# Splitting the x store and load DMAs of the gathered embeddings into one transfer per 32-partition quadrant, with the semaphore counts rescaled

A Trainium2 kernel in raw Bass, reviewed for correctness before it was run.

## The reference

~~~python
import numpy as np
import jax
import jax.numpy as jnp
def _softmax(x, axis=-1):
    return jax.nn.softmax(x, axis=axis)
def _gelu(x):
    return jax.nn.gelu(x, approximate=True)
def _silu(x):
    return jax.nn.silu(x)
def _sigmoid(x):
    return jax.nn.sigmoid(x)
def _layernorm(x, axis=-1, eps=1e-05):
    m = jnp.mean(x, axis=axis, keepdims=True)
    v = jnp.var(x, axis=axis, keepdims=True)
    return (x - m) / jnp.sqrt(v + eps)
def _scatter_add(tgt, idx, src, axis=0):
    return tgt.at[idx].add(src)
def _segment_sum(src, seg, n):
    return jax.ops.segment_sum(src, seg, n)
kernel_name = 'mk_dlrm_tower_d1_rec_r8_9929d6'
def setup_inputs(seed: int=0):
    np.random.seed(seed)
    _w = jnp.asarray
    def _rec_inputs():
        import jax
        import jax.numpy as jnp
        _tk = jax.random.key(seed)
        dense_ctx = jax.random.normal(jax.random.fold_in(_tk, 190), (1024, 16), jnp.float32)
        ids = jnp.stack([jax.random.randint(jax.random.fold_in(_tk, 200 + f), (1024,), 0, v, jnp.int32) for f, v in enumerate([12500, 1250, 125000, 12500, 12500, 12500, 1000, 125000, 125000, 12500, 1000, 1000, 1000, 1000, 1000, 1250, 125000, 1250, 1000, 125000, 125000, 125000, 1000, 1250, 1250, 12500, 1250, 1250, 1000, 1000, 1000, 1250])], axis=1)
        tbl_0 = 0.05 * jax.random.normal(jax.random.fold_in(_tk, 500 + 0), (12500, 32), jnp.float32)
        tbl_1 = 0.05 * jax.random.normal(jax.random.fold_in(_tk, 500 + 1), (1250, 32), jnp.float32)
        tbl_2 = 0.05 * jax.random.normal(jax.random.fold_in(_tk, 500 + 2), (125000, 32), jnp.float32)
        tbl_3 = 0.05 * jax.random.normal(jax.random.fold_in(_tk, 500 + 3), (12500, 32), jnp.float32)
        tbl_4 = 0.05 * jax.random.normal(jax.random.fold_in(_tk, 500 + 4), (12500, 32), jnp.float32)
        tbl_5 = 0.05 * jax.random.normal(jax.random.fold_in(_tk, 500 + 5), (12500, 32), jnp.float32)
        tbl_6 = 0.05 * jax.random.normal(jax.random.fold_in(_tk, 500 + 6), (1000, 32), jnp.float32)
        tbl_7 = 0.05 * jax.random.normal(jax.random.fold_in(_tk, 500 + 7), (125000, 32), jnp.float32)
        tbl_8 = 0.05 * jax.random.normal(jax.random.fold_in(_tk, 500 + 8), (125000, 32), jnp.float32)
        tbl_9 = 0.05 * jax.random.normal(jax.random.fold_in(_tk, 500 + 9), (12500, 32), jnp.float32)
        tbl_10 = 0.05 * jax.random.normal(jax.random.fold_in(_tk, 500 + 10), (1000, 32), jnp.float32)
        tbl_11 = 0.05 * jax.random.normal(jax.random.fold_in(_tk, 500 + 11), (1000, 32), jnp.float32)
        tbl_12 = 0.05 * jax.random.normal(jax.random.fold_in(_tk, 500 + 12), (1000, 32), jnp.float32)
        tbl_13 = 0.05 * jax.random.normal(jax.random.fold_in(_tk, 500 + 13), (1000, 32), jnp.float32)
        tbl_14 = 0.05 * jax.random.normal(jax.random.fold_in(_tk, 500 + 14), (1000, 32), jnp.float32)
        tbl_15 = 0.05 * jax.random.normal(jax.random.fold_in(_tk, 500 + 15), (1250, 32), jnp.float32)
        tbl_16 = 0.05 * jax.random.normal(jax.random.fold_in(_tk, 500 + 16), (125000, 32), jnp.float32)
        tbl_17 = 0.05 * jax.random.normal(jax.random.fold_in(_tk, 500 + 17), (1250, 32), jnp.float32)
        tbl_18 = 0.05 * jax.random.normal(jax.random.fold_in(_tk, 500 + 18), (1000, 32), jnp.float32)
        tbl_19 = 0.05 * jax.random.normal(jax.random.fold_in(_tk, 500 + 19), (125000, 32), jnp.float32)
        tbl_20 = 0.05 * jax.random.normal(jax.random.fold_in(_tk, 500 + 20), (125000, 32), jnp.float32)
        tbl_21 = 0.05 * jax.random.normal(jax.random.fold_in(_tk, 500 + 21), (125000, 32), jnp.float32)
        tbl_22 = 0.05 * jax.random.normal(jax.random.fold_in(_tk, 500 + 22), (1000, 32), jnp.float32)
        tbl_23 = 0.05 * jax.random.normal(jax.random.fold_in(_tk, 500 + 23), (1250, 32), jnp.float32)
        tbl_24 = 0.05 * jax.random.normal(jax.random.fold_in(_tk, 500 + 24), (1250, 32), jnp.float32)
        tbl_25 = 0.05 * jax.random.normal(jax.random.fold_in(_tk, 500 + 25), (12500, 32), jnp.float32)
        tbl_26 = 0.05 * jax.random.normal(jax.random.fold_in(_tk, 500 + 26), (1250, 32), jnp.float32)
        tbl_27 = 0.05 * jax.random.normal(jax.random.fold_in(_tk, 500 + 27), (1250, 32), jnp.float32)
        tbl_28 = 0.05 * jax.random.normal(jax.random.fold_in(_tk, 500 + 28), (1000, 32), jnp.float32)
        tbl_29 = 0.05 * jax.random.normal(jax.random.fold_in(_tk, 500 + 29), (1000, 32), jnp.float32)
        tbl_30 = 0.05 * jax.random.normal(jax.random.fold_in(_tk, 500 + 30), (1000, 32), jnp.float32)
        tbl_31 = 0.05 * jax.random.normal(jax.random.fold_in(_tk, 500 + 31), (1250, 32), jnp.float32)
        _rk = jax.random.fold_in(_tk, 7)
        W_top1 = 0.0830455 * jax.random.normal(jax.random.fold_in(_tk, 801), (145, 512), jnp.float32)
        W_top2 = 0.0441942 * jax.random.normal(jax.random.fold_in(_tk, 802), (512, 256), jnp.float32)
        W_top3 = 0.0625 * jax.random.normal(jax.random.fold_in(_tk, 803), (256, 1), jnp.float32)
        b_top1 = jnp.zeros((512,), jnp.float32)
        b_top2 = jnp.zeros((256,), jnp.float32)
        return (dense_ctx, ids, tbl_0, tbl_1, tbl_2, tbl_3, tbl_4, tbl_5, tbl_6, tbl_7, tbl_8, tbl_9, tbl_10, tbl_11, tbl_12, tbl_13, tbl_14, tbl_15, tbl_16, tbl_17, tbl_18, tbl_19, tbl_20, tbl_21, tbl_22, tbl_23, tbl_24, tbl_25, tbl_26, tbl_27, tbl_28, tbl_29, tbl_30, tbl_31, W_top1, b_top1, W_top2, b_top2, W_top3)
    dense_ctx, ids, tbl_0, tbl_1, tbl_2, tbl_3, tbl_4, tbl_5, tbl_6, tbl_7, tbl_8, tbl_9, tbl_10, tbl_11, tbl_12, tbl_13, tbl_14, tbl_15, tbl_16, tbl_17, tbl_18, tbl_19, tbl_20, tbl_21, tbl_22, tbl_23, tbl_24, tbl_25, tbl_26, tbl_27, tbl_28, tbl_29, tbl_30, tbl_31, W_top1, b_top1, W_top2, b_top2, W_top3 = _rec_inputs()
    def _L0_rec_setup():
        import jax, jax.numpy as jnp
        import numpy as np
        def _cin(x, Ws, bs):
            B, F, D = x.shape
            h = x
            directs = []
            n_layers = len(Ws)
            for i, (W, b) in enumerate(zip(Ws, bs)):
                O = W.shape[0]
                H = h.shape[1]
                z = jnp.einsum('bhd,bmd,ohm->bod', h, x, W.reshape(O, H, F))
                z = jax.nn.relu(z + b[None, :, None])
                if i < n_layers - 1:
                    half = O // 2
                    h, direct = (z[:, :half, :], z[:, half:, :])
                else:
                    direct = z
                directs.append(direct)
            out = jnp.concatenate(directs, axis=1)
            return jnp.sum(out, axis=-1)
        key = jax.random.key(seed)
        ks = jax.random.split(key, 4)
        B, F, D = (256, 32, 32)
        x = jax.random.normal(ks[0], (B, F, D), dtype=jnp.float32)
        W0 = jax.random.normal(ks[1], (128, 32 * F), dtype=jnp.float32) * 0.05
        W1 = jax.random.normal(ks[2], (128, 64 * F), dtype=jnp.float32) * 0.05
        W2 = jax.random.normal(ks[3], (1, 64 * F), dtype=jnp.float32) * 0.05
        return {'x': x, 'W0': W0, 'b0': jnp.zeros((128,), jnp.float32), 'W1': W1, 'b1': jnp.zeros((128,), jnp.float32), 'W2': W2, 'b2': jnp.zeros((1,), jnp.float32)}
    _L0_rec_all = _L0_rec_setup()
    _L0_rec_in = {k: v for k, v in _L0_rec_all.items() if k in ('W0', 'b0', 'W1', 'b1', 'W2', 'b2')}
    del _L0_rec_all
    return {'dense_ctx': dense_ctx, 'ids': ids, 'tbl_0': tbl_0, 'tbl_1': tbl_1, 'tbl_2': tbl_2, 'tbl_3': tbl_3, 'tbl_4': tbl_4, 'tbl_5': tbl_5, 'tbl_6': tbl_6, 'tbl_7': tbl_7, 'tbl_8': tbl_8, 'tbl_9': tbl_9, 'tbl_10': tbl_10, 'tbl_11': tbl_11, 'tbl_12': tbl_12, 'tbl_13': tbl_13, 'tbl_14': tbl_14, 'tbl_15': tbl_15, 'tbl_16': tbl_16, 'tbl_17': tbl_17, 'tbl_18': tbl_18, 'tbl_19': tbl_19, 'tbl_20': tbl_20, 'tbl_21': tbl_21, 'tbl_22': tbl_22, 'tbl_23': tbl_23, 'tbl_24': tbl_24, 'tbl_25': tbl_25, 'tbl_26': tbl_26, 'tbl_27': tbl_27, 'tbl_28': tbl_28, 'tbl_29': tbl_29, 'tbl_30': tbl_30, 'tbl_31': tbl_31, 'W_top1': W_top1, 'b_top1': b_top1, 'W_top2': W_top2, 'b_top2': b_top2, 'W_top3': W_top3, 'L0_rec_W0': _L0_rec_in['W0'], 'L0_rec_b0': _L0_rec_in['b0'], 'L0_rec_W1': _L0_rec_in['W1'], 'L0_rec_b1': _L0_rec_in['b1'], 'L0_rec_W2': _L0_rec_in['W2'], 'L0_rec_b2': _L0_rec_in['b2']}
def reference(dense_ctx, ids, tbl_0, tbl_1, tbl_2, tbl_3, tbl_4, tbl_5, tbl_6, tbl_7, tbl_8, tbl_9, tbl_10, tbl_11, tbl_12, tbl_13, tbl_14, tbl_15, tbl_16, tbl_17, tbl_18, tbl_19, tbl_20, tbl_21, tbl_22, tbl_23, tbl_24, tbl_25, tbl_26, tbl_27, tbl_28, tbl_29, tbl_30, tbl_31, W_top1, b_top1, W_top2, b_top2, W_top3, L0_rec_W0, L0_rec_b0, L0_rec_W1, L0_rec_b1, L0_rec_W2, L0_rec_b2):
    import jax
    import jax.numpy as jnp
    def _L0_rec_ref(x, W0, b0, W1, b1, W2, b2):
        import jax, jax.numpy as jnp
        import numpy as np
        def _cin(x, Ws, bs):
            B, F, D = x.shape
            h = x
            directs = []
            n_layers = len(Ws)
            for i, (W, b) in enumerate(zip(Ws, bs)):
                O = W.shape[0]
                H = h.shape[1]
                z = jnp.einsum('bhd,bmd,ohm->bod', h, x, W.reshape(O, H, F))
                z = jax.nn.relu(z + b[None, :, None])
                if i < n_layers - 1:
                    half = O // 2
                    h, direct = (z[:, :half, :], z[:, half:, :])
                else:
                    direct = z
                directs.append(direct)
            out = jnp.concatenate(directs, axis=1)
            return jnp.sum(out, axis=-1)
        return _cin(x, (W0, W1, W2), (b0, b1, b2))
    e = jnp.stack([tbl_0[ids[:, 0]], tbl_1[ids[:, 1]], tbl_2[ids[:, 2]], tbl_3[ids[:, 3]], tbl_4[ids[:, 4]], tbl_5[ids[:, 5]], tbl_6[ids[:, 6]], tbl_7[ids[:, 7]], tbl_8[ids[:, 8]], tbl_9[ids[:, 9]], tbl_10[ids[:, 10]], tbl_11[ids[:, 11]], tbl_12[ids[:, 12]], tbl_13[ids[:, 13]], tbl_14[ids[:, 14]], tbl_15[ids[:, 15]], tbl_16[ids[:, 16]], tbl_17[ids[:, 17]], tbl_18[ids[:, 18]], tbl_19[ids[:, 19]], tbl_20[ids[:, 20]], tbl_21[ids[:, 21]], tbl_22[ids[:, 22]], tbl_23[ids[:, 23]], tbl_24[ids[:, 24]], tbl_25[ids[:, 25]], tbl_26[ids[:, 26]], tbl_27[ids[:, 27]], tbl_28[ids[:, 28]], tbl_29[ids[:, 29]], tbl_30[ids[:, 30]], tbl_31[ids[:, 31]]], axis=1)
    z = _L0_rec_ref(e, L0_rec_W0, L0_rec_b0, L0_rec_W1, L0_rec_b1, L0_rec_W2, L0_rec_b2)
    z = z.reshape(z.shape[0], -1)
    h = jnp.concatenate([z, dense_ctx], axis=1)
    h = jnp.maximum(h @ W_top1 + b_top1, 0.0)
    h = jnp.maximum(h @ W_top2 + b_top2, 0.0)
    y = h @ W_top3
    return y
_drawn_inputs = setup_inputs
def setup_inputs(seed=0):
    import zlib
    import numpy as np
    out = dict(_drawn_inputs(seed))
    spreads = {'b_top1': (0.0, 2.0),
     'b_top2': (0.0, 0.447),
     'L0_rec_b0': (0.0, 0.1),
     'L0_rec_b1': (0.0, 0.1)}
    factors = {'tbl_0': 8.0,
     'tbl_1': 8.0,
     'tbl_2': 8.0,
     'tbl_3': 8.0,
     'tbl_4': 8.0,
     'tbl_5': 8.0,
     'tbl_6': 8.0,
     'tbl_7': 8.0,
     'tbl_8': 8.0,
     'tbl_9': 8.0,
     'tbl_10': 8.0,
     'tbl_11': 8.0,
     'tbl_12': 8.0,
     'tbl_13': 8.0,
     'tbl_14': 8.0,
     'tbl_15': 8.0,
     'tbl_16': 8.0,
     'tbl_17': 8.0,
     'tbl_18': 8.0,
     'tbl_19': 8.0,
     'tbl_20': 8.0,
     'tbl_21': 8.0,
     'tbl_22': 8.0,
     'tbl_23': 8.0,
     'tbl_24': 8.0,
     'tbl_25': 8.0,
     'tbl_26': 8.0,
     'tbl_27': 8.0,
     'tbl_28': 8.0,
     'tbl_29': 8.0,
     'tbl_30': 8.0,
     'tbl_31': 8.0,
     'L0_rec_W0': 8.0,
     'L0_rec_W1': 3.63,
     'L0_rec_W2': 8.0,
     'dense_ctx': 3.712}
    for name, (base, spread) in spreads.items():
        noise = np.random.default_rng([zlib.crc32(name.encode()), seed]).standard_normal(out[name].shape)
        drawn = base * np.exp(spread * noise) if base else spread * noise
        out[name] = jnp.asarray(drawn.astype(out[name].dtype))
    for name, factor in factors.items():
        out[name] = (out[name] * factor).astype(out[name].dtype)
    return out
~~~

## The kernel before

This version passed the check below.

~~~python
from contextlib import ExitStack
import concourse.bass as bass
from concourse import mybir
F32 = mybir.dt.float32
F32R = mybir.dt.float32r
I32 = mybir.dt.int32
ALU = mybir.AluOpType
ACT = mybir.ActivationFunctionType
AX_X = mybir.AxisListType.X
P = 128
BANK = 512
BATCH, FIELDS, DIM = 1024, 32, 32
HID = 64
CHUNK = 1024
ROWS = CHUNK // DIM
CHUNKS = BATCH * DIM // CHUNK
QUADS = P // FIELDS
PART = CHUNK // QUADS
GATHERS = PART // DIM
ROLLS = 4
H_ROLL = 16
UNROLL = 4
PAIR = 2
PAIRS0 = ROLLS // PAIR
PAIRS1 = ROLLS
RING = 3
SPLIT_RING = 2
DENSE = 16
TOP1, TOP2 = 512, 256
M1, M2 = TOP1 // P, TOP2 // P
BATCH_HALVES = BATCH // BANK
def x_shift(quad, b):
    return ROLLS * quad + b
def first0(c):
    return (c - 1) * (PAIRS0 + PAIRS1) + PAIRS0 if not isinstance(c, int) or c > 0 else 0
def first1(c):
    return c * (PAIRS0 + PAIRS1) + PAIRS0 + (0 if is_last(c) else PAIRS0)
def slot0(c):
    return first0(c) % RING if isinstance(c, int) else first0(1) % RING
def slot1(c):
    return first1(c) % RING if isinstance(c, int) else first1(1) % RING
def is_last(c):
    return isinstance(c, int) and c == CHUNKS - 1
def is_first(c):
    return isinstance(c, int) and c == 0
def not_first(c, n=1):
    return not isinstance(c, int) or c >= n
def y_partition(j):
    return FIELDS * j
assert (PAIRS0 + PAIRS1) % RING == 0 and PAIRS1 % SPLIT_RING == 0
def build_tower(nc, gather_ids, row_base, table, w0, w0_swapped, w1_whole, w1_split, w2, b0, b1, b2,
                dense_t, wt1a, wt1b, bt1, wt2, bt2, wt3, out):
    with ExitStack() as ctx:
        def sb(name, shape, dt=F32):
            return ctx.enter_context(nc.sbuf_tensor(name, shape, dt))
        def psum(name, cols):
            return ctx.enter_context(nc.psum_tensor(name, [P, cols], F32))
        def sem(name):
            return ctx.enter_context(nc.semaphore(name))
        x_dram = nc.dram_tensor("x_dram", [CHUNKS, 2, FIELDS, CHUNK], F32).ap()
        w0_sb = sb("w0_sb", [P, ROLLS, P])
        w16_sb = sb("w16_sb", [P, QUADS, P], F32R)
        w1_sb = sb("w1_sb", [P, PAIRS1 * PAIR, P])
        w1_hi = sb("w1_hi", [P, PAIRS1 * PAIR, P], F32R)
        w1_lo = sb("w1_lo", [P, PAIRS1 * PAIR, P], F32R)
        w2_sb = sb("w2_sb", [P, QUADS, HID])
        b0_sb = sb("b0_sb", [P, 1])
        b1_sb = sb("b1_sb", [P, 1])
        b2_sb = sb("b2_sb", [P, 1])
        half_ones = sb("half_ones", [P, FIELDS])
        wt1a_sb = sb("wt1a_sb", [P, TOP1])
        wt1b_sb = sb("wt1b_sb", [P, TOP1])
        wt2_sb = sb("wt2_sb", [P, M1, TOP2])
        wt3_sb = sb("wt3_sb", [P, M2])
        bt1_sb = sb("bt1_sb", [P, M1])
        bt2_sb = sb("bt2_sb", [P, M2])
        ids_sb = sb("ids_sb", [P, CHUNKS * GATHERS], I32)
        base_sb = sb("base_sb", [P, UNROLL * GATHERS], I32)
        rows_sb = sb("rows_sb", [P, UNROLL * GATHERS], I32)
        table_warm = sb("table_warm", [P, 1])
        gathered = sb("gathered", [P, UNROLL, PART])
        x_part = sb("x_part", [P, 2, PART])
        x_part16 = sb("x_part16", [P, 2, PART])
        x_base = sb("x_base", [P, 2, CHUNK])
        x_roll = sb("x_roll", [P, 2, ROLLS, CHUNK])
        h_roll = sb("h_roll", [P, 2, ROLLS, CHUNK])
        raw16 = sb("raw16", [P, PART])
        hi16 = sb("hi16", [P, PART], F32R)
        lo16 = sb("lo16", [P, PART], F32R)
        prod = sb("prod", [P, RING, PAIR, CHUNK])
        raw = sb("raw", [P, PAIR, CHUNK])
        prod_hi = sb("prod_hi", [P, SPLIT_RING, PAIR, CHUNK], F32R)
        prod_lo = sb("prod_lo", [P, SPLIT_RING, PAIR, CHUNK], F32R)
        direct = sb("direct", [P, 2, CHUNK])
        h2 = sb("h2", [P, 2, BANK])
        h2v = sb("h2v", [P, UNROLL, BANK])
        z2_sb = sb("z2_sb", [P, BANK])
        z2_sum = sb("z2_sum", [P, CHUNKS // UNROLL * (BANK // DIM)])
        top_a = sb("top_a", [P, BATCH])
        top_b = sb("top_b", [P, BATCH])
        w0_swap = h2v[:, 0, :].rearrange("p (t n) -> p t n", n=P)
        w16_raw = h2v[:, 1, :].rearrange("p (t n) -> p t n", n=P)
        w1_raw = h2v[:, 2:4, :].rearrange("p a (t n) -> p (a t) n", n=P)
        w16_swap = z2_sb[:, :].rearrange("p (t n) -> p t n", n=P)
        w16_rest = h2[:, 0, :].rearrange("p (t n) -> p t n", n=P)
        mlp1 = h_roll[:, 0, :, :]
        mlp1_hi = prod_hi[:, :, :, :].rearrange("p s k n -> p (s k) n")
        mlp1_lo = prod_lo[:, :, :, :].rearrange("p s k n -> p (s k) n")
        wt2_hi = w1_hi[:, :, :].rearrange("p t n -> p (t n)").rearrange("p (k n) -> p k n", n=TOP2)
        wt2_lo = w1_lo[:, :, :].rearrange("p t n -> p (t n)").rearrange("p (k n) -> p k n", n=TOP2)
        mlp2 = x_roll[:, 0, 0:M2, :]
        y_sb = direct[:, 0, 0:BANK]
        z0_ps = psum("z0_ps", CHUNK)
        z1_ps = psum("z1_ps", CHUNK)
        v_ps = psum("v_ps", BANK)
        z2_ps = psum("z2_ps", BANK)
        mlp_ps = psum("mlp_ps", 2 * BANK)
        mlp_banks = [t[:, k * BANK:(k + 1) * BANK] for t in (z0_ps, mlp_ps, z1_ps) for k in range(2)]
        ids_loaded = sem("ids_loaded")
        rows_made = sem("rows_made")
        gather_done = [sem(f"gather_done{u}") for u in range(UNROLL)]
        x_stored = [sem(f"x_stored{s}") for s in range(2)]
        x_base_loaded = [sem(f"x_base_loaded{s}") for s in range(2)]
        x_part_loaded = [sem(f"x_part_loaded{s}") for s in range(2)]
        x_roll_loaded = [[sem(f"x_roll_loaded{s}_{b}") for b in range(ROLLS)] for s in range(2)]
        w0_loaded = sem("w0_loaded")
        w1_loaded = sem("w1_loaded")
        biases_loaded = sem("biases_loaded")
        mlp_loaded = sem("mlp_loaded")
        w16_loaded = sem("w16_loaded")
        w0_ready = sem("w0_ready")
        w16_summed = sem("w16_summed")
        w16_hi_ready = sem("w16_hi_ready")
        w16_rest_ready = sem("w16_rest_ready")
        w16_rest_placed = sem("w16_rest_placed")
        w16_ready = sem("w16_ready")
        w1_hi_ready = sem("w1_hi_ready")
        w1_ready = sem("w1_ready")
        ones_zeroed = sem("ones_zeroed")
        ones_ready = sem("ones_ready")
        top_b_zeroed = sem("top_b_zeroed")
        raw16_ready = sem("raw16_ready")
        hi16_ready = sem("hi16_ready")
        lo16_ready = sem("lo16_ready")
        pairs16_used = sem("pairs16_used")
        first_tile_ready = sem("first_tile_ready")
        prod_ready = sem("prod_ready")
        prod_used = sem("prod_used")
        raw_ready = sem("raw_ready")
        hi_ready = sem("hi_ready")
        lo_ready = sem("lo_ready")
        split_used = sem("split_used")
        v_done = sem("v_done")
        z2_done = sem("z2_done")
        h1_ready = sem("h1_ready")
        h1_rolled = [[sem(f"h1_rolled{s}_{a}") for a in range(1, ROLLS)] for s in range(2)]
        direct0_ready = sem("direct0_ready")
        direct1_ready = sem("direct1_ready")
        h2_ready = sem("h2_ready")
        h2v_ready = sem("h2v_ready")
        direct_summed = sem("direct_summed")
        z2_relu = sem("z2_relu")
        z2_summed = sem("z2_summed")
        z2_row = [sem(f"z2_row{j}") for j in range(BATCH_HALVES)]
        mlp_done = sem("mlp_done")
        mlp_relu = sem("mlp_relu")
        mlp1_rounded = sem("mlp1_rounded")
        mlp1_split = sem("mlp1_split")
        wt2_hi_ready = sem("wt2_hi_ready")
        wt2_ready = sem("wt2_ready")
        y_ready = [sem(f"y_ready{j}") for j in range(BATCH_HALVES)]
        y_stored = sem("y_stored")
        def wait(eng, s, value):
            if not isinstance(value, int) or value > 0:
                eng.wait_ge(s, value)
        def settled(eng, value):
            return value if isinstance(value, int) else eng.snap(eng.to_reg(value))
        def over_chunks(eng, step):
            groups = CHUNKS // UNROLL
            for u in range(UNROLL):
                step(u, u, 0)
            with eng.Fori(1, groups - 1) as group:
                for u in range(UNROLL):
                    step(group * UNROLL + u, u, group)
            for u in range(UNROLL):
                step((groups - 1) * UNROLL + u, u, groups - 1)
        def row_of_z2(eng, j, u, h):
            groups = CHUNKS // UNROLL // BATCH_HALVES
            rows = BANK // DIM
            row = top_b[0:1, :].rearrange("p (g u h r) -> p u h g r", u=UNROLL, h=2, r=rows)
            sums = z2_sum[FIELDS * u + h:FIELDS * u + h + 1, :].rearrange("p (g r) -> p g r", r=rows)
            eng.dma_start(row[:, u, h, j * groups:(j + 1) * groups, :], sums[:, j * groups:(j + 1) * groups, :]
                          ).then_inc(z2_row[j], 16)
        block = ctx.enter_context(nc.Block())
        @block.gpsimd
        def _(pool):
            nc.gpsimd.memset(half_ones[:, :], 0.0).then_inc(ones_zeroed, 1)
            pool.wait_ge(ones_zeroed, 1)
            nc.gpsimd.memset(half_ones[0:HID, 0:1], 1.0).then_inc(ones_ready, 1)
            nc.gpsimd.memset(half_ones[HID:P, 1:2], 1.0).then_inc(ones_ready, 1)
            pool.wait_ge(ids_loaded, 32)
            pool.wait_ge(ones_ready, 2)
            def gather_group(group):
                cols = UNROLL * GATHERS
                made = settled(pool, group + 1)
                for u in range(UNROLL):
                    wait(pool, gather_done[u], 16 * GATHERS * group)
                    if not isinstance(group, int):
                        pool.wait_ge(x_stored[u % 2], 16 * (group * UNROLL + u - UNROLL - u % 2 + 2))
                nc.gpsimd.tensor_tensor(rows_sb[:, :], ids_sb[:, bass.ds(group * cols, cols)], base_sb[:, :],
                                        ALU.add).then_inc(rows_made, 1)
                pool.wait_ge(ids_loaded, 32)
                pool.wait_ge(rows_made, made)
                for u in range(UNROLL):
                    for g in range(GATHERS):
                        col = u * GATHERS + g
                        nc.gpsimd.indirect_dma_start(
                            gathered[:, u, g * DIM:(g + 1) * DIM], None, table,
                            bass.IndirectOffsetOnAxis(ap=rows_sb[:, col:col + 1], axis=0),
                        ).then_inc(gather_done[u], 16)
            gather_group(0)
            with pool.Fori(1, CHUNKS // UNROLL) as group:
                gather_group(group)
        @block.sync
        def _(sp):
            def store_x(c, u, group):
                at = c * (2 * FIELDS * CHUNK)
                sp.wait_ge(gather_done[u], (group + 1) * (16 * GATHERS))
                for copy in range(2):
                    to = bass.AP(x_dram.tensor, at + copy * (FIELDS * CHUNK),
                                 [[PART, QUADS], [CHUNK, FIELDS], [1, PART]])
                    sp.dma_start(to, gathered[:, u, :]).then_inc(x_stored[u % 2], 16)
            def load_x(c, u):
                s = u % 2
                at = c * (2 * FIELDS * CHUNK)
                reuses = not_first(c, 2)
                stored = settled(sp, 16 * (c - s + 2))
                if reuses:
                    before = settled(sp, c - 1)
                    products0_before = settled(sp, first0(c - 2) + PAIRS0)
                    products1_before = [settled(sp, first1(c - 2) + b + 1) for b in range(ROLLS)]
                sp.wait_ge(x_stored[s], stored)
                if reuses:
                    sp.wait_ge(prod_ready, products0_before)
                sp.dma_start(x_base[:, s, :], bass.AP(x_dram.tensor, at, [[0, QUADS], [CHUNK, FIELDS], [1, CHUNK]])
                             ).then_inc(x_base_loaded[s], 16)
                for b in range(ROLLS):
                    if reuses:
                        sp.wait_ge(prod_ready, products1_before[b])
                        if b == 0 and is_first(c - 2):
                            sp.wait_ge(raw_ready, 1)
                    src = bass.AP(x_dram.tensor, at + x_shift(0, b) * CHUNK,
                                  [[x_shift(1, 0) * CHUNK, QUADS], [CHUNK, FIELDS], [1, CHUNK]])
                    sp.dma_start(x_roll[:, s, b, :], src).then_inc(x_roll_loaded[s][b], 16)
                if reuses:
                    sp.wait_ge(v_done, before)
                    sp.wait_ge(raw16_ready, before)
                sp.dma_start(x_part[:, s, :], bass.AP(x_dram.tensor, at,
                                                      [[PART, QUADS], [CHUNK, FIELDS], [1, PART]])
                             ).then_inc(x_part_loaded[s], 16)
                sp.dma_start(x_part16[:, s, :], bass.AP(x_dram.tensor, at + FIELDS // 2 * CHUNK,
                                                        [[PART, QUADS], [CHUNK, FIELDS], [1, PART]])
                             ).then_inc(x_part_loaded[s], 16)
            def step(c, u, group):
                store_x(c, u, group)
                load_x(c, u)
            sp.dma_start(ids_sb[:, :], gather_ids).then_inc(ids_loaded, 16)
            over_chunks(sp, step)
            sp.wait_ge(top_b_zeroed, 1)
            for j in range(BATCH_HALVES):
                sp.wait_ge(z2_summed, CHUNKS // UNROLL // BATCH_HALVES * (j + 1))
                for u in range(UNROLL):
                    for h in range(2):
                        if j < BATCH_HALVES - 1 or h == 1:
                            row_of_z2(sp, j, u, h)
        @block.vector
        def _(dve):
            nc.vector.memset(top_b[:, :], 0.0).then_inc(top_b_zeroed, 1)
            dve.wait_ge(w0_loaded, 32)
            nc.vector.tensor_tensor(w0_sb[:, :, :], w0_sb[:, :, :], w0_swap, ALU.add).then_inc(w0_ready, 1)
            dve.wait_ge(w16_loaded, 32)
            nc.vector.tensor_tensor(w16_raw, w16_raw, w16_swap, ALU.add).then_inc(w16_summed, 1)
            dve.wait_ge(w16_summed, 1)
            nc.vector.tensor_copy(w16_sb[:, :, :], w16_raw).then_inc(w16_hi_ready, 1)
            dve.wait_ge(w16_hi_ready, 1)
            nc.vector.tensor_tensor(w16_rest, w16_raw, w16_sb[:, :, :], ALU.subtract).then_inc(w16_rest_ready, 1)
            def twice(ap):
                return ap.unsqueeze(1).to_broadcast([P, PAIR, CHUNK])
            def whole(n, slot, in0, in1):
                wait(dve, prod_used, n - RING + 1)
                nc.vector.tensor_tensor(prod[:, slot % RING, :, :], in0, in1, ALU.mult).then_inc(prod_ready, 1)
            def products0(c, u):
                s = u % 2
                dve.wait_ge(x_base_loaded[s], (c - s + 2) * 8)
                if is_first(c):
                    dve.wait_ge(x_roll_loaded[s][0], 16)
                    nc.vector.tensor_tensor(prod[:, 0, 0, :], x_base[:, s, :], x_roll[:, s, 0, :], ALU.mult
                                            ).then_inc(first_tile_ready, 1)
                    dve.wait_ge(x_roll_loaded[s][1], 16)
                    nc.vector.tensor_tensor(prod[:, 0, 1, :], x_base[:, s, :], x_roll[:, s, 1, :], ALU.mult
                                            ).then_inc(prod_ready, 1)
                for k in range(1 if is_first(c) else 0, PAIRS0):
                    for b in range(k * PAIR, (k + 1) * PAIR):
                        dve.wait_ge(x_roll_loaded[s][b], (c - s + 2) * 8)
                    whole(first0(c) + k, slot0(c) + k, twice(x_base[:, s, :]), x_roll[:, s, k * PAIR:(k + 1) * PAIR, :])
                dve.wait_ge(x_part_loaded[s], (c - s + 2) * 16)
                wait(dve, lo16_ready, c)
                nc.vector.tensor_tensor(raw16[:, :], x_part[:, s, :], x_part16[:, s, :], ALU.mult
                                        ).then_inc(raw16_ready, 1)
            def split_rest16(c):
                dve.wait_ge(hi16_ready, c + 1)
                wait(dve, pairs16_used, c)
                nc.vector.tensor_tensor(lo16[:, :], raw16[:, :], hi16[:, :], ALU.subtract).then_inc(lo16_ready, 1)
            def split_product(c, u, b):
                s = u % 2
                if b == 0:
                    for a in range(PAIR, ROLLS):
                        dve.wait_ge(h1_rolled[s][a - 1], (c - s + 2) * 16)
                wait(dve, lo_ready, c * PAIRS1 + b)
                nc.vector.tensor_tensor(raw[:, :, :], h_roll[:, s, PAIR:2 * PAIR, :], twice(x_roll[:, s, b, :]),
                                        ALU.mult).then_inc(raw_ready, 1)
            def split_rest(c, b):
                dve.wait_ge(hi_ready, c * PAIRS1 + b + 1)
                slot = b % SPLIT_RING
                nc.vector.tensor_tensor(prod_lo[:, slot, :, :], raw[:, :, :], prod_hi[:, slot, :, :], ALU.subtract
                                        ).then_inc(lo_ready, 1)
            def layer2(c, u, group):
                dve.wait_ge(v_done, c + 1)
                dve.wait_ge(h2_ready, 2 * (c + 1))
                wait(dve, z2_done, group)
                nc.vector.tensor_tensor(h2v[:, u, :], v_ps[:, :], h2[:, u % 2, :], ALU.mult).then_inc(h2v_ready, 1)
            def sum_direct(c, u):
                dve.wait_ge(direct0_ready, c + 1)
                dve.wait_ge(direct1_ready, c + 1)
                nc.vector.tensor_reduce(top_a[:, bass.ds(c * ROWS, ROWS)],
                                        direct[:, u % 2, :].rearrange("p (r d) -> p r d", d=DIM),
                                        AX_X, ALU.add).then_inc(direct_summed, 1)
            def sum_z2(group):
                dve.wait_ge(z2_relu, group + 1)
                cols = BANK // DIM
                nc.vector.tensor_reduce(z2_sum[:, bass.ds(group * cols, cols)],
                                        z2_sb[:, :].rearrange("p (r d) -> p r d", d=DIM),
                                        AX_X, ALU.add).then_inc(z2_summed, 1)
            def step(c, u, group):
                s = u % 2
                if not is_last(c):
                    products0(c + 1, (u + 1) % UNROLL)
                dve.wait_ge(h1_ready, 2 * (c + 1))
                dve.wait_ge(h1_rolled[s][0], (c - s + 2) * 16)
                for b in range(ROLLS):
                    split_last = b == 0 and is_first(c)
                    if not split_last:
                        split_product(c, u, b)
                    if b == 0 and not is_last(c):
                        split_rest16(c + 1)
                    whole(first1(c) + b, slot1(c) + b, h_roll[:, s, 0:PAIR, :], twice(x_roll[:, s, b, :]))
                    if split_last:
                        split_product(c, u, b)
                    if b == 1 and not_first(c):
                        sum_direct(c - 1, (u - 1) % UNROLL)
                    split_rest(c, b)
                    if b == 1 and not_first(c):
                        layer2(c - 1, (u - 1) % UNROLL, group if u else group - 1)
                    if b == 3 and u == 1 and not_first(c, UNROLL):
                        sum_z2(group - 1)
            dve.wait_ge(w16_rest_placed, 16 * QUADS)
            nc.vector.tensor_copy(w16_sb[:, :, :], w16_raw).then_inc(w16_ready, 1)
            products0(0, 0)
            split_rest16(0)
            dve.wait_ge(w1_loaded, 48)
            nc.vector.tensor_copy(w1_hi[:, :, :], w1_raw).then_inc(w1_hi_ready, 1)
            dve.wait_ge(w1_hi_ready, 1)
            nc.vector.tensor_tensor(w1_lo[:, :, :], w1_raw, w1_hi[:, :, :], ALU.subtract).then_inc(w1_ready, 1)
            over_chunks(dve, step)
            layer2(CHUNKS - 1, UNROLL - 1, CHUNKS // UNROLL - 1)
            sum_direct(CHUNKS - 1, UNROLL - 1)
            sum_z2(CHUNKS // UNROLL - 1)
            dve.wait_ge(mlp_loaded, 16 * 7)
            dve.wait_ge(split_used, CHUNKS * PAIRS1)
            nc.vector.tensor_copy(wt2_hi, wt2_sb[:, :, :]).then_inc(wt2_hi_ready, 1)
            dve.wait_ge(wt2_hi_ready, 1)
            nc.vector.tensor_tensor(wt2_lo, wt2_sb[:, :, :], wt2_hi, ALU.subtract).then_inc(wt2_ready, 1)
            for n in range(BATCH_HALVES * M1):
                j, m = divmod(n, M1)
                cols = slice(j * BANK, (j + 1) * BANK)
                dve.wait_ge(mlp1_rounded, n + 1)
                nc.vector.tensor_tensor(mlp1_lo[:, m, cols], mlp1[:, m, cols], mlp1_hi[:, m, cols], ALU.subtract
                                        ).then_inc(mlp1_split, 1)
            n = BATCH_HALVES * (M1 + M2) + 1
            dve.wait_ge(mlp_done, n + 1)
            p = y_partition(1)
            nc.vector.tensor_copy(y_sb[p:p + 1, :], mlp_banks[n % len(mlp_banks)][p:p + 1, :]).then_inc(y_ready[1], 1)
        @block.tensor
        def _(pe):
            def mm(*args, **kw):
                return nc.tensor.matmul(*args, **kw)
            def over_banks(ps, weights, tile, start=False, stop=False):
                for j in range(CHUNK // BANK):
                    cols = slice(j * BANK, (j + 1) * BANK)
                    last = mm(ps[:, cols], weights, tile[:, cols], start=start, stop=stop)
                return last
            def whole(ps, n, slot, weights, start=False, stop=False):
                first = isinstance(n, int) and n == 0
                pe.wait_ge(first_tile_ready if first else prod_ready, 1 if first else n + 1)
                over_banks(ps, weights[:, 0, :], prod[:, slot % RING, 0, :], start=start)
                if first:
                    pe.wait_ge(prod_ready, 1)
                return over_banks(ps, weights[:, 1, :], prod[:, slot % RING, 1, :], stop=stop).then_inc(prod_used, 1)
            def split(ps, c, b, stop=False):
                pe.wait_ge(lo_ready, c * PAIRS1 + b + 1)
                slot = b % SPLIT_RING
                for k in range(PAIR):
                    t = b * PAIR + k
                    over_banks(ps, w1_hi[:, t, :], prod_hi[:, slot, k, :])
                    over_banks(ps, w1_hi[:, t, :], prod_lo[:, slot, k, :])
                    last = over_banks(ps, w1_lo[:, t, :], prod_hi[:, slot, k, :], stop=stop and k == PAIR - 1)
                return last.then_inc(split_used, 1)
            def layer0(c, u):
                wait(pe, h1_ready, 2 * c)
                wait(pe, direct0_ready, c)
                for k in range(PAIRS0):
                    whole(z0_ps, first0(c) + k, slot0(c) + k, w0_sb[:, k * PAIR:(k + 1) * PAIR, :], start=k == 0)
            def layer0_pairs16(c):
                pe.wait_ge(lo16_ready, c + 1)
                for q in range(QUADS):
                    cols = slice(q * PART, (q + 1) * PART)
                    mm(z0_ps[:, cols], w16_sb[:, q, :], hi16[:, :], start=False, stop=False)
                    last = mm(z0_ps[:, cols], w16_sb[:, q, :], lo16[:, :], start=False,
                              stop=(q + 1) * PART % BANK == 0)
                last.then_inc(pairs16_used, 1)
            def layer2_v(c, u):
                wait(pe, h2v_ready, c)
                for q in range(QUADS):
                    half, at = divmod(q * PART, BANK)
                    last = mm(v_ps[half * HID:(half + 1) * HID, at:at + PART], w2_sb[:, q, :],
                              x_part[:, u % 2, :], start=True, stop=True)
                last.then_inc(v_done, 1)
            def layer2_sum(h2v_count, z2_relu_count):
                pe.wait_ge(h2v_ready, h2v_count)
                wait(pe, z2_relu, z2_relu_count)
                for u in range(UNROLL):
                    last = mm(z2_ps[FIELDS * u:FIELDS * (u + 1), :], half_ones[:, :], h2v[:, u, :],
                              start=True, stop=True)
                last.then_inc(z2_done, 1)
            def step(c, u, group):
                if not is_last(c):
                    layer0(c + 1, (u + 1) % UNROLL)
                    layer0_pairs16(c + 1)
                wait(pe, h2_ready, 2 * c)
                wait(pe, direct1_ready, c)
                for b in range(ROLLS):
                    whole(z1_ps, first1(c) + b, slot1(c) + b, w1_sb[:, b * PAIR:(b + 1) * PAIR, :], start=b == 0)
                    split(z1_ps, c, b, stop=b == ROLLS - 1)
                    if b == 1:
                        layer2_v(c, u)
                    if b == 2 and u == 0 and not_first(c):
                        layer2_sum(c, group - 1)
            pe.wait_ge(w0_ready, 1)
            layer0(0, 0)
            pe.wait_ge(w16_ready, 1)
            layer0_pairs16(0)
            pe.wait_ge(w1_ready, 1)
            pe.wait_ge(ones_ready, 2)
            over_chunks(pe, step)
            banks = len(mlp_banks)
            def free_bank(n):
                wait(pe, mlp_relu, n - banks + 1)
                return mlp_banks[n % banks]
            def top1_a(n):
                j, m = divmod(n, M1)
                mm(free_bank(n), wt1a_sb[:, m * P:(m + 1) * P], top_a[:, j * BANK:(j + 1) * BANK],
                   start=True, stop=False)
            def top1_b(n):
                j, m = divmod(n, M1)
                mm(mlp_banks[n % banks], wt1b_sb[:, m * P:(m + 1) * P], top_b[:, j * BANK:(j + 1) * BANK],
                   start=False, stop=True).then_inc(mlp_done, 1)
            pe.wait_ge(mlp_loaded, 16 * 7)
            pe.wait_ge(direct0_ready, CHUNKS)
            pe.wait_ge(h1_ready, 2 * CHUNKS)
            pe.wait_ge(direct_summed, CHUNKS // BATCH_HALVES)
            pe.wait_ge(z2_row[0], 16 * 2 * UNROLL)
            for n in range(M1):
                if n == M1 // 2:
                    layer2_sum(CHUNKS, CHUNKS // UNROLL - 1)
                top1_a(n)
                top1_b(n)
            pe.wait_ge(h2_ready, 2 * CHUNKS)
            pe.wait_ge(direct_summed, CHUNKS)
            for n in range(M1, 2 * M1):
                top1_a(n)
            pe.wait_ge(z2_row[1], 16 * 2 * UNROLL)
            for n in range(M1, 2 * M1):
                top1_b(n)
            n = BATCH_HALVES * M1
            pe.wait_ge(wt2_ready, 1)
            for j in range(BATCH_HALVES):
                cols = slice(j * BANK, (j + 1) * BANK)
                for m in range(M2):
                    to = free_bank(n)
                    outs = slice(m * P, (m + 1) * P)
                    for k in range(M1):
                        pe.wait_ge(mlp1_split, j * M1 + k + 1)
                        mm(to, wt2_hi[:, k, outs], mlp1_hi[:, k, cols], start=k == 0, stop=False)
                        mm(to, wt2_hi[:, k, outs], mlp1_lo[:, k, cols], start=False, stop=False)
                        last = mm(to, wt2_lo[:, k, outs], mlp1_hi[:, k, cols], start=False, stop=k == M1 - 1)
                    last.then_inc(mlp_done, 1)
                    n += 1
            to = [free_bank(n + j) for j in range(BATCH_HALVES)]
            for k in range(M2):
                pe.wait_ge(mlp_relu, BATCH_HALVES * M1 + (BATCH_HALVES - 1) * M2 + k + 1)
                for j in range(BATCH_HALVES):
                    p = y_partition(j)
                    last = mm(to[j][p:p + 1, :], wt3_sb[:, k:k + 1], mlp2[:, k, j * BANK:(j + 1) * BANK],
                              start=k == 0, stop=k == M2 - 1)
                    if k == M2 - 1:
                        last.then_inc(mlp_done, 1)
        @block.scalar
        def _(act):
            act.dma_start(base_sb[:, :], row_base).then_inc(ids_loaded, 16)
            act.dma_start(b0_sb[:, :], b0).then_inc(biases_loaded, 16)
            act.dma_start(w0_sb[:, :, :], w0[:, 0:ROLLS, :]).then_inc(w0_loaded, 16)
            act.dma_start(w0_swap, w0_swapped[:, 0:ROLLS, :]).then_inc(w0_loaded, 16)
            act.dma_start(w16_raw, w0[:, ROLLS:, :]).then_inc(w16_loaded, 16)
            act.dma_start(w16_swap, w0_swapped[:, ROLLS:, :]).then_inc(w16_loaded, 16)
            act.dma_start(b1_sb[:, :], b1).then_inc(biases_loaded, 16)
            act.dma_start(b2_sb[:, :], b2).then_inc(biases_loaded, 16)
            act.dma_start(w1_raw, w1_split).then_inc(w1_loaded, 16)
            act.dma_start(w1_sb[:, :, :], w1_whole).then_inc(w1_loaded, 16)
            act.dma_start(w2_sb[:, :, :], w2).then_inc(w1_loaded, 16)
            act.dma_start(wt1a_sb[:, :], wt1a).then_inc(mlp_loaded, 16)
            act.dma_start(wt1b_sb[:, :], wt1b).then_inc(mlp_loaded, 16)
            act.dma_start(wt2_sb[:, :, :], wt2).then_inc(mlp_loaded, 16)
            act.dma_start(wt3_sb[:, :], wt3).then_inc(mlp_loaded, 16)
            act.dma_start(bt1_sb[:, :], bt1).then_inc(mlp_loaded, 16)
            act.dma_start(bt2_sb[:, :], bt2).then_inc(mlp_loaded, 16)
            act.wait_ge(top_b_zeroed, 1)
            act.dma_start(top_b[1:1 + DENSE, :], dense_t).then_inc(mlp_loaded, 16)
            def relu0(c, u):
                s = u % 2
                act.wait_ge(pairs16_used, c + 1)
                if not_first(c, 2):
                    act.wait_ge(prod_ready, first1(c - 2) + PAIRS1)
                for half in range(2):
                    nc.scalar.activation(h_roll[half * HID:(half + 1) * HID, s, 0, :], z0_ps[0:HID, :], ACT.Relu,
                                         bias=b0_sb[0:HID, :]).then_inc(h1_ready, 1)
                wait(act, direct_summed, c - 1)
                nc.scalar.activation(direct[0:HID, s, :], z0_ps[HID:P, :], ACT.Relu,
                                     bias=b0_sb[HID:P, :]).then_inc(direct0_ready, 1)
                act.wait_ge(h1_ready, 2 * (c + 1))
                for a in range(1, ROLLS):
                    r = H_ROLL * a
                    act.dma_start(h_roll[0:P - r, s, a, :], h_roll[r:P, s, 0, :]).then_inc(h1_rolled[s][a - 1], 16)
                    act.dma_start(h_roll[P - r:P, s, a, :], h_roll[0:r, s, 0, :]).then_inc(h1_rolled[s][a - 1], 16)
            def relu1(c, u):
                s = u % 2
                act.wait_ge(split_used, (c + 1) * PAIRS1)
                wait(act, h2v_ready, c - 1)
                for half in range(2):
                    nc.scalar.activation(h2[half * HID:(half + 1) * HID, s, :],
                                         z1_ps[0:HID, half * BANK:(half + 1) * BANK], ACT.Relu,
                                         bias=b1_sb[0:HID, :]).then_inc(h2_ready, 1)
                nc.scalar.activation(direct[HID:P, s, :], z1_ps[HID:P, :], ACT.Relu,
                                     bias=b1_sb[HID:P, :]).then_inc(direct1_ready, 1)
            def relu2(done, summed):
                act.wait_ge(z2_done, done)
                wait(act, z2_summed, summed)
                nc.scalar.activation(z2_sb[:, :], z2_ps[:, :], ACT.Relu, bias=b2_sb[:, :]).then_inc(z2_relu, 1)
            def round_products(c, b):
                act.wait_ge(raw_ready, c * PAIRS1 + b + 1)
                wait(act, split_used, c * PAIRS1 + b + 1 - SPLIT_RING)
                nc.scalar.copy(prod_hi[:, b % SPLIT_RING, :, :], raw[:, :, :]).then_inc(hi_ready, 1)
            def round_pairs16(c):
                act.wait_ge(raw16_ready, c + 1)
                wait(act, pairs16_used, c)
                nc.scalar.copy(hi16[:, :], raw16[:, :]).then_inc(hi16_ready, 1)
            def step(c, u, group):
                if not is_last(c):
                    round_pairs16(c + 1)
                round_products(c, 0)
                if not_first(c):
                    relu1(c - 1, (u - 1) % UNROLL)
                round_products(c, 1)
                if not is_last(c):
                    relu0(c + 1, (u + 1) % UNROLL)
                round_products(c, 2)
                round_products(c, 3)
                if u == 0 and not_first(c):
                    relu2(group, group - 1)
            act.wait_ge(biases_loaded, 48)
            nc.scalar.activation(table_warm[:, :], b0_sb[:, :], ACT.Relu)
            act.wait_ge(w16_rest_ready, 1)
            for q in range(QUADS):
                rows = slice(q * FIELDS + FIELDS // 2, (q + 1) * FIELDS)
                act.dma_start(w16_raw[rows, q, :], w16_rest[rows, q, :]).then_inc(w16_rest_placed, 16)
            round_pairs16(0)
            relu0(0, 0)
            over_chunks(act, step)
            relu1(CHUNKS - 1, UNROLL - 1)
            def relu_mlp(n, to, bias):
                act.wait_ge(mlp_done, n + 1)
                nc.scalar.activation(to, mlp_banks[n % len(mlp_banks)], ACT.Relu, bias=bias).then_inc(mlp_relu, 1)
            act.wait_ge(mlp_loaded, 16 * 7)
            act.wait_ge(prod_ready, first1(CHUNKS - 1) + PAIRS1)
            def round_mlp1(n):
                j, m = divmod(n, M1)
                cols = slice(j * BANK, (j + 1) * BANK)
                act.wait_ge(mlp_relu, n + 1)
                nc.scalar.copy(mlp1_hi[:, m, cols], mlp1[:, m, cols]).then_inc(mlp1_rounded, 1)
            act.wait_ge(split_used, CHUNKS * PAIRS1)
            for n in range(BATCH_HALVES * M1):
                if n == M1 // 2:
                    relu2(CHUNKS // UNROLL, CHUNKS // UNROLL - 1)
                j, m = divmod(n, M1)
                relu_mlp(n, mlp1[:, m, j * BANK:(j + 1) * BANK], bt1_sb[:, m:m + 1])
                if n == M1 // 2:
                    act.wait_ge(z2_summed, CHUNKS // UNROLL)
                    for u in range(UNROLL):
                        row_of_z2(act, BATCH_HALVES - 1, u, 0)
                if n > 0:
                    round_mlp1(n - 1)
            round_mlp1(BATCH_HALVES * M1 - 1)
            for j in range(BATCH_HALVES):
                for m in range(M2):
                    n = BATCH_HALVES * M1 + j * M2 + m
                    relu_mlp(n, mlp2[:, m, j * BANK:(j + 1) * BANK], bt2_sb[:, m:m + 1])
            n = BATCH_HALVES * (M1 + M2)
            act.wait_ge(mlp_done, n + 1)
            nc.scalar.copy(y_sb[0:1, :], mlp_banks[n % len(mlp_banks)][0:1, :]).then_inc(y_ready[0], 1)
            for j in range(BATCH_HALVES):
                act.wait_ge(y_ready[j], 1)
                p = y_partition(j)
                act.dma_start(out[j * BANK:(j + 1) * BANK, :].rearrange("b o -> o b"), y_sb[p:p + 1, :]
                              ).then_inc(y_stored, 16)
            act.wait_ge(y_stored, 16 * BATCH_HALVES)
def lay_out(inputs):
    import numpy as np
    a = {k: np.asarray(v) for k, v in inputs.items()}
    tables = [a[f"tbl_{f}"] for f in range(FIELDS)]
    first_row = np.cumsum([0] + [t.shape[0] for t in tables[:-1]]).astype(np.int32)
    r = np.arange(P)
    quad, i = r // FIELDS, r % FIELDS
    arrays = {"table": np.concatenate(tables, axis=0)}
    arrays["gather_ids"] = a["ids"].reshape(CHUNKS, QUADS, GATHERS, FIELDS).transpose(1, 3, 0, 2).reshape(P, -1)
    arrays["row_base"] = np.repeat(first_row[i][:, None], UNROLL * GATHERS, axis=1)
    w0 = a["L0_rec_W0"].reshape(P, FIELDS, FIELDS)
    w0_tiles = np.zeros((P, ROLLS + QUADS, P), w0.dtype)
    w0_swapped = np.zeros_like(w0_tiles)
    for b in range(ROLLS):
        j = (i + x_shift(quad, b)) % FIELDS
        w0_tiles[:, b, :] = w0[:, i, j].T
        keep = r[i != j]
        w0_swapped[keep, b, :] = w0[:, j[keep], i[keep]].T
    low = np.arange(FIELDS // 2)
    for q in range(QUADS):
        for rows in (q * FIELDS + low, q * FIELDS + low + FIELDS // 2):
            w0_tiles[rows, ROLLS + q, :] = w0[:, low, low + FIELDS // 2].T
            w0_swapped[rows, ROLLS + q, :] = w0[:, low + FIELDS // 2, low].T
    arrays["w0"], arrays["w0_swapped"] = w0_tiles, w0_swapped
    w1 = a["L0_rec_W1"].reshape(P, HID, FIELDS)
    for name, copies in (("w1_whole", range(0, PAIR)), ("w1_split", range(PAIR, ROLLS))):
        arrays[name] = np.stack([w1[:, (r + H_ROLL * k) % HID, (i + x_shift(quad, b)) % FIELDS].T
                                 for b in range(ROLLS) for k in copies], axis=1)
    w2 = a["L0_rec_W2"].reshape(HID, FIELDS)
    w2_tiles = np.zeros((P, QUADS, HID), w2.dtype)
    for q in range(QUADS):
        w2_tiles[q * FIELDS:(q + 1) * FIELDS, q, :] = w2.T
    arrays["w2"] = w2_tiles
    arrays["b0"], arrays["b1"] = a["L0_rec_b0"][:, None], a["L0_rec_b1"][:, None]
    arrays["b2"] = np.repeat(a["L0_rec_b2"][:, None], P, axis=0)
    arrays["dense_t"] = a["dense_ctx"].T
    arrays["wt1a"] = a["W_top1"][:P]
    arrays["wt1b"] = np.pad(a["W_top1"][P:], ((0, P - 1 - DENSE), (0, 0)))
    arrays["bt1"] = a["b_top1"].reshape(M1, P).T
    arrays["wt2"] = a["W_top2"].reshape(M1, P, TOP2).transpose(1, 0, 2)
    arrays["bt2"] = a["b_top2"].reshape(M2, P).T
    arrays["wt3"] = a["W_top3"].reshape(M2, P).T
    return {k: np.ascontiguousarray(v) for k, v in arrays.items()}
_ORDER = ["gather_ids", "row_base", "table", "w0", "w0_swapped", "w1_whole", "w1_split", "w2", "b0", "b1", "b2",
          "dense_t", "wt1a", "wt1b", "bt1", "wt2", "bt2", "wt3"]
def kernel(**inputs):
    import numpy as _np
    import concourse.bacc as _bacc
    from concourse import mybir as _mybir
    from concourse.bass_utils import run_bass_kernel_spmd as _run
    nc = _bacc.Bacc("TRN2", target_bir_lowering=False, num_devices=1)
    laid = lay_out(inputs)
    arrays, args = {}, []
    for name in _ORDER:
        arrays[f"in_{name}"] = laid[name]
        args.append(nc.dram_tensor(f"in_{name}", laid[name].shape, _mybir.dt.from_np(laid[name].dtype),
                                   kind="ExternalInput").ap())
    out = nc.dram_tensor("out_y", (BATCH, 1), _mybir.dt.from_np(_np.dtype("float32")), kind="ExternalOutput").ap()
    build_tower(nc, *args, out)
    r = _run(nc, [arrays], core_ids=[0])
    return r.results[0]["out_y"]
~~~

## The change

Each `sp` transfer between SBUF and `x_dram` covered 128 partitions through a DRAM pattern whose outermost dimension was `QUADS` = 4, which limits how many DMA engines one transfer can use. The change issues one DMA per quadrant, so both sides of every transfer have `FIELDS` = 32 as the slowest dimension and can spread over 16 engines. The same bytes move to the same places. Each semaphore that counts these transfers gets four times the increments, and its waits are scaled by `QUADS`.

~~~diff
--- before.py
+++ after.py
@@ -205,9 +205,9 @@
                 made = settled(pool, group + 1)
                 for u in range(UNROLL):
                     wait(pool, gather_done[u], 16 * GATHERS * group)
                     if not isinstance(group, int):
-                        pool.wait_ge(x_stored[u % 2], 16 * (group * UNROLL + u - UNROLL - u % 2 + 2))
+                        pool.wait_ge(x_stored[u % 2], QUADS * 16 * (group * UNROLL + u - UNROLL - u % 2 + 2))
                 nc.gpsimd.tensor_tensor(rows_sb[:, :], ids_sb[:, bass.ds(group * cols, cols)], base_sb[:, :],
                                         ALU.add).then_inc(rows_made, 1)
                 pool.wait_ge(ids_loaded, 32)
                 pool.wait_ge(rows_made, made)
@@ -226,42 +226,48 @@
             def store_x(c, u, group):
                 at = c * (2 * FIELDS * CHUNK)
                 sp.wait_ge(gather_done[u], (group + 1) * (16 * GATHERS))
                 for copy in range(2):
-                    to = bass.AP(x_dram.tensor, at + copy * (FIELDS * CHUNK),
-                                 [[PART, QUADS], [CHUNK, FIELDS], [1, PART]])
-                    sp.dma_start(to, gathered[:, u, :]).then_inc(x_stored[u % 2], 16)
+                    for q in range(QUADS):
+                        to = bass.AP(x_dram.tensor, at + copy * (FIELDS * CHUNK) + q * PART,
+                                     [[CHUNK, FIELDS], [1, PART]])
+                        sp.dma_start(to, gathered[q * FIELDS:(q + 1) * FIELDS, u, :]).then_inc(x_stored[u % 2], 16)
             def load_x(c, u):
                 s = u % 2
                 at = c * (2 * FIELDS * CHUNK)
                 reuses = not_first(c, 2)
-                stored = settled(sp, 16 * (c - s + 2))
+                stored = settled(sp, QUADS * 16 * (c - s + 2))
                 if reuses:
                     before = settled(sp, c - 1)
                     products0_before = settled(sp, first0(c - 2) + PAIRS0)
                     products1_before = [settled(sp, first1(c - 2) + b + 1) for b in range(ROLLS)]
                 sp.wait_ge(x_stored[s], stored)
                 if reuses:
                     sp.wait_ge(prod_ready, products0_before)
-                sp.dma_start(x_base[:, s, :], bass.AP(x_dram.tensor, at, [[0, QUADS], [CHUNK, FIELDS], [1, CHUNK]])
-                             ).then_inc(x_base_loaded[s], 16)
+                for q in range(QUADS):
+                    sp.dma_start(x_base[q * FIELDS:(q + 1) * FIELDS, s, :],
+                                 bass.AP(x_dram.tensor, at, [[CHUNK, FIELDS], [1, CHUNK]])
+                                 ).then_inc(x_base_loaded[s], 16)
                 for b in range(ROLLS):
                     if reuses:
                         sp.wait_ge(prod_ready, products1_before[b])
                         if b == 0 and is_first(c - 2):
                             sp.wait_ge(raw_ready, 1)
-                    src = bass.AP(x_dram.tensor, at + x_shift(0, b) * CHUNK,
-                                  [[x_shift(1, 0) * CHUNK, QUADS], [CHUNK, FIELDS], [1, CHUNK]])
-                    sp.dma_start(x_roll[:, s, b, :], src).then_inc(x_roll_loaded[s][b], 16)
+                    for q in range(QUADS):
+                        src = bass.AP(x_dram.tensor, at + x_shift(q, b) * CHUNK, [[CHUNK, FIELDS], [1, CHUNK]])
+                        sp.dma_start(x_roll[q * FIELDS:(q + 1) * FIELDS, s, b, :], src
+                                     ).then_inc(x_roll_loaded[s][b], 16)
                 if reuses:
                     sp.wait_ge(v_done, before)
                     sp.wait_ge(raw16_ready, before)
-                sp.dma_start(x_part[:, s, :], bass.AP(x_dram.tensor, at,
-                                                      [[PART, QUADS], [CHUNK, FIELDS], [1, PART]])
-                             ).then_inc(x_part_loaded[s], 16)
-                sp.dma_start(x_part16[:, s, :], bass.AP(x_dram.tensor, at + FIELDS // 2 * CHUNK,
-                                                        [[PART, QUADS], [CHUNK, FIELDS], [1, PART]])
-                             ).then_inc(x_part_loaded[s], 16)
+                for q in range(QUADS):
+                    rows = slice(q * FIELDS, (q + 1) * FIELDS)
+                    sp.dma_start(x_part[rows, s, :], bass.AP(x_dram.tensor, at + q * PART,
+                                                             [[CHUNK, FIELDS], [1, PART]])
+                                 ).then_inc(x_part_loaded[s], 16)
+                    sp.dma_start(x_part16[rows, s, :], bass.AP(x_dram.tensor, at + FIELDS // 2 * CHUNK + q * PART,
+                                                               [[CHUNK, FIELDS], [1, PART]])
+                                 ).then_inc(x_part_loaded[s], 16)
             def step(c, u, group):
                 store_x(c, u, group)
                 load_x(c, u)
             sp.dma_start(ids_sb[:, :], gather_ids).then_inc(ids_loaded, 16)
@@ -290,21 +296,21 @@
                 wait(dve, prod_used, n - RING + 1)
                 nc.vector.tensor_tensor(prod[:, slot % RING, :, :], in0, in1, ALU.mult).then_inc(prod_ready, 1)
             def products0(c, u):
                 s = u % 2
-                dve.wait_ge(x_base_loaded[s], (c - s + 2) * 8)
+                dve.wait_ge(x_base_loaded[s], (c - s + 2) * (QUADS * 8))
                 if is_first(c):
-                    dve.wait_ge(x_roll_loaded[s][0], 16)
+                    dve.wait_ge(x_roll_loaded[s][0], QUADS * 16)
                     nc.vector.tensor_tensor(prod[:, 0, 0, :], x_base[:, s, :], x_roll[:, s, 0, :], ALU.mult
                                             ).then_inc(first_tile_ready, 1)
-                    dve.wait_ge(x_roll_loaded[s][1], 16)
+                    dve.wait_ge(x_roll_loaded[s][1], QUADS * 16)
                     nc.vector.tensor_tensor(prod[:, 0, 1, :], x_base[:, s, :], x_roll[:, s, 1, :], ALU.mult
                                             ).then_inc(prod_ready, 1)
                 for k in range(1 if is_first(c) else 0, PAIRS0):
                     for b in range(k * PAIR, (k + 1) * PAIR):
-                        dve.wait_ge(x_roll_loaded[s][b], (c - s + 2) * 8)
+                        dve.wait_ge(x_roll_loaded[s][b], (c - s + 2) * (QUADS * 8))
                     whole(first0(c) + k, slot0(c) + k, twice(x_base[:, s, :]), x_roll[:, s, k * PAIR:(k + 1) * PAIR, :])
-                dve.wait_ge(x_part_loaded[s], (c - s + 2) * 16)
+                dve.wait_ge(x_part_loaded[s], (c - s + 2) * (QUADS * 16))
                 wait(dve, lo16_ready, c)
                 nc.vector.tensor_tensor(raw16[:, :], x_part[:, s, :], x_part16[:, s, :], ALU.mult
                                         ).then_inc(raw16_ready, 1)
             def split_rest16(c):
~~~

## The check

The check is the build for the chip, then a run in the instruction-level simulator with its race detector on. The run must end, and the outputs must be finite and agree with the reference within bounds. The ways it can end:

A. it passes
B. a data race: two accesses to the same memory (SBUF, PSUM or DRAM) that nothing orders, a PSUM bank conflict among them
C. a semaphore race: a wait that different increments can meet, or an increment or clear that is not ordered with a wait and can change what the wait sees
D. deadlock or hang: instructions wait on each other for ever, whether the build finds the cycle, the simulator stops, or the run times out
E. NaN or inf turns up in an output or on the way
F. wrong values: finite, but they differ from the reference by more than the check allows
G. a read of memory that was never written or still holds another tile's data, or an access out of bounds
H. the build refuses the kernel: no space, an operand or instruction that the hardware rules do not allow, or a check of the builder such as low-precision accumulation
I. the chip stops the program with an error

## The review, before the run

**Motive.** The Trainium skill's DMA page says the engine count is the largest k up to 16 that divides both slowest non-unit dims. That was 4 for (4, 128) and is 16 for (32, 32). The edit changes addresses, counts and the number of instructions, and removes no wait.

**Addresses.**
- `store_x`: quadrant q, row i goes to `at + copy*32768 + q*256 + i*1024`, as in the old three-dimensional pattern. The largest offset is 32768+768+31744+255 = 65535, the last element of the chunk.
- `x_roll`: the old offset was (b + 4q + i)·CHUNK, and `x_shift(q, b)` is 4q+b. The highest row is 15+31 = 46 of 64.
- `x_base`: the step-0 broadcast becomes four identical reads.
- `x_part` and `x_part16` start at `at + q*PART` and `at + 16*CHUNK + q*PART`, as before.
- Shapes agree: [32, 256] or [32, 1024] on both sides.

**Counts, with s = c mod 2 and (c-s)/2+1 chunks of that parity.**
- `x_stored[s]` takes 8 DMAs, or 128, per chunk, so the total is 64(c-s+2). `load_x` waits for `QUADS * 16 * (c - s + 2)`. Pool at group 1 waits for 128 at u=0 and u=1, and 256 at u=2 and u=3, all exact.
- `x_base_loaded[s]` and each `x_roll_loaded[s][b]` take 64 per chunk, so 32(c-s+2). The waits use `QUADS * 8`. The two special waits for chunk 0 are `QUADS * 16` = 64.
- `x_part_loaded[s]` takes 128 per chunk. The wait is 64(c-s+2).
- Every wait on these names is in Pool's `gather_group`, in `load_x` or in `products0`, and all were rescaled. The largest value is 2048, against 1024 already reached by `gather_done`.

**Can later increments meet an earlier wait?** Each threshold equals everything issued on its semaphore up to and including the chunk it guards.
- SP passes the `x_stored[s]` wait for c before it issues the stores of c+2.
- The c+2 load of `x_base` waits for `prod_ready` at `first0(c)+PAIRS0`, after DVE consumed that count.
- Each roll load waits for `products1_before[b]`, which is later still.
- The part loads wait for `raw16_ready` and `v_done`.

No partial sum from a mixture of chunks can pass.

**Reuse in flight.** All reuse waits stand before the new `for q` loops, including `raw_ready` for chunk 2. `gathered` is rewritten only after Pool's full `x_stored` count. `layer2_v` on PE reads `x_part` with no direct wait. It is ordered through `raw16_ready`, `hi16_ready` and `lo16_ready`, and DVE now waits for all eight part DMAs before `raw16`.

**Overlap among the new DMAs.** SBUF destinations are disjoint quadrants. The four DRAM stores of one copy interleave inside each 1024-element row, but 256-wide column ranges are disjoint. A detector using bounding ranges would object. However, `row_of_z2` already has unordered interleaved DMA writes into `top_b[0:1]`, and that version passed.

**Deadlock.** SP gains 27 DMAs per chunk (9 becomes 36). They need nothing beyond the waits already there, and no new dependency edge between engines appears.

**Uninitialised data.** Every quadrant of every buffer is still filled: four DMAs of 32 partitions cover all 128. Both copies in `x_dram` are complete before any shifted row is read.

**Numerics.** Products, splits and matmuls are untouched.

**Least trust.** The SP `Fori` body deserves the least. Dynamic-address DMAs per trip go from 36 to 144, with about 27 distinct offsets from `at` per step beside seven `settled` registers. If address values were held for the whole body, register allocation could fail at build. The live set is small if values are dropped after their last use: `at`, a few reused offsets and the settled values. The old body already had 36 dynamic DMAs and 28 settled values.

Chances: A 86%, B 3%, C 2%, D 2%, E 0.5%, F 1.5%, G 1%, H 3.5%, I 0.5%.

Forecast: A

## The result

The version passed the check. It also gave the right result on a Trainium2 chip.

## Which parts matter

Each of these was run through the same check:

- the change without its part at lines 230 to 232 (from `to = bass.AP(x_dram.tensor, at + copy * (FIELDS * CHUNK),`) of the kernel before: deadlocked ("DeadlockException: Deadlock detected! / simulate(): machine quiescent with 41 timeline(s) still parked — deadlock: /   core 0 I-1299: parked on SemWait { wait: SyncWait { sync_type: semaphore, id: 108, ant_name: Some("x_base_loaded0"), wait_mode: sem_ge_imm, wait_value: Some(64), wait_reg: None }, receive_overhead_ns: 11 }")
- the change without its part at lines 258 to 263 (from `sp.dma_start(x_part[:, s, :], bass.AP(x_dram.tensor, at,`) of the kernel before: deadlocked ("DeadlockException: Deadlock detected! / simulate(): machine quiescent with 29 timeline(s) still parked — deadlock: /   core 0 I-1307: parked on SemWait { wait: SyncWait { sync_type: semaphore, id: 110, ant_name: Some("x_part_loaded0"), wait_mode: sem_ge_imm, wait_value: Some(128), wait_reg: None }, receive_overhead_ns: 7 }")
- the change without its part at lines 294 to 306 (from `dve.wait_ge(x_base_loaded[s], (c - s + 2) * 8)`) of the kernel before: read memory that it had not written, or went out of bounds ("RuntimeError: Attempt to read data for sbuf tensor x_part16 (id: 28) accessed memory that's partially uninitialized")

## Why

**Counts scaled at both ends.** The change issues four times as many DMAs on each of these semaphores and scales every wait by `QUADS`. In chunk 0, `x_base_loaded[0]` receives 4 × 16 = 64 and DVE waits for (0-0+2) × 32 = 64. `x_part_loaded[0]` receives 8 × 16 = 128 and the wait is 128. `x_stored[0]` receives 128, which is what `QUADS * 16 * (c - s + 2)` gives.

**Store side, decided by a run.** With the old two stores per chunk kept, the run deadlocked. In code order, SP's `store_x` of chunk 0 adds only 32. Next comes `sp.wait_ge(x_stored[s], stored)`, which needs 128, and the `x_base` DMAs stand after it. The stores of chunk 2, which could add more, also stand after it.

DVE stands at the first wait of `products0(0, 0)`, needing 64. The message shows that wait, `x_base_loaded0` at 64. DVE therefore waits for SP, and SP waits for its own unissued stores. SP's own wait is found by counting; the printed text does not name it.

**Part loads, decided by a run.** With the two old part loads kept, DVE parked on `x_part_loaded0` at 128, having 32. SP could not add more. In chunk 2 its part loads come after the roll loads, and the first of those waits for `prod_ready` at `first1(0) + 1` = 5. DVE had published only two products when it reached the part wait.

**DVE waits, decided by a run.** With the old waits kept, the part wait of chunk 0 would be 32 of 128. The run failed on a partly unwritten `x_part16`, the second operand of the `raw16` product. The base and roll waits would also have been a quarter of the total. Why they were not reported first is not shown.

**Several DMAs in flight on one semaphore.** The Trainium skill's page "DMA: Bandwidth & Descriptors" warns that a later transfer's early engine increments can fill the count meant for an earlier one. Here each threshold equals everything issued on that semaphore up to and including the chunk it guards, and the next round's DMAs are held back until that count has been reached:
- Stores of chunk c+2 follow SP's full `x_stored[s]` wait for chunk c. This also protects Pool's wait on the same semaphore.
- The base load of c+2 follows `sp.wait_ge(prod_ready, products0_before)`. DVE publishes that count only after its base wait for c.
- Each roll load of c+2 follows `products1_before[b]`, which is later in DVE's order than the roll wait.
- The part loads of c+2 follow `sp.wait_ge(raw16_ready, before)`, and DVE increments that after its part wait.

**Reuse.** All reuse waits stand ahead of the new `for q` loops, so every quadrant is covered. Placing a `for q` loop's first transfer ahead of its wait could expose a buffer still being read (not run).

**Addresses.** `x_shift(q, b)` is 4q+b, the same row that the old outer step `x_shift(1, 0) * CHUNK` reached. `q * PART` replaces the old outer step `PART`. A wrong quadrant offset could give finite, wrong values (not run).

**Not settled.** The Pool wait, the `load_x` wait on `x_stored`, and the base and roll loads were not left out in any run; counting covers them. Pool's old counts at group 1, 32 for u=0 and u=1 and 64 for u=2 and u=3, would let `gathered` be rewritten while stores still read it (not run). No timing is shown, so the spread over more engines is not shown to help.

## On a chip

A simulator pass alone leaves open the real order in which the up to 16 engines of each of several in-flight DMAs add to a shared semaphore. The full-count waits, with the next round's DMAs held back until they are met, do not depend on that order. The version also gave the right result on a Trainium2 chip, though nothing shown says whether it is faster there.

## The review in hindsight

The forecast was right. The deciding step was the table of increments against waits, together with "Every wait on these names is in Pool's `gather_group`, in `load_x` or in `products0`, and all were rescaled." The runs with parts left out bear this out in both directions. Too few increments against scaled waits deadlocked twice, and scaled increments against old waits read unwritten bytes of `x_part16`.

The section "Can later increments meet an earlier wait?" then closed the remaining opening. An exact total would not be enough if the next round's DMAs could add to it early, and the review named a line that holds each of them back.

The chance it gave to register pressure in the SP `Fori` body did not come true: the kernel built with 144 dynamic DMAs per trip. Its point that DVE's part wait also covers `layer2_v` on PE, through `raw16_ready`, `hi16_ready` and `lo16_ready`, follows from the code.

## What to carry to other kernels

When one DMA becomes N on the same semaphore, list every wait on that semaphore on every engine and recount all of them together, special first-trip waits included. In the runs here, scaled waits without the matching increments deadlocked, and scaled increments without DVE's scaled waits let a reader in before its data. Then check that each wait asks for everything issued on that semaphore up to the transfers it guards, and that the next round's DMAs on it are issued only after that count has been reached. The Trainium skill's DMA page explains why a partial count proves nothing about which bytes have landed.
